# A change to a kernel

A Trainium2 kernel in raw Bass. Each change is traced through the code before it is run; then its result is given, and at the end why.

## The inputs

The reference program's inputs, by name, type and shape:

~~~text
x: float32 [4, 256, 256]
ctx_1024: float32 [4, 4096, 256]
L0_xattn_Wq1: float32 [256, 512]
L0_xattn_Wk1: float32 [256, 512]
L0_xattn_Wv1: float32 [256, 512]
L0_xattn_Wk2: float32 [256, 512]
L0_xattn_Wv2: float32 [256, 512]
L0_xattn_Wo: float32 [512, 256]
L0_xattn_bo: float32 [256]
L0_attn_ln_w: float32 [256]
L0_attn_ln_b: float32 [256]
L0_attn_r_w1: float32 [256, 128]
L0_attn_r_b1: float32 [128]
L0_attn_r_w2: float32 [128, 1]
L0_attn_r_b2: float32 [1]
L0_attn_Wq: float32 [256, 256]
L0_attn_bq: float32 [256]
L0_attn_Wk: float32 [256, 256]
L0_attn_bk: float32 [256]
L0_attn_Wv: float32 [256, 256]
L0_attn_bv: float32 [256]
L0_attn_Wo: float32 [256, 256]
L0_attn_bo: float32 [256]
L0_attn_in_w: float32 [256, 1024]
L0_attn_conv_w: float32 [512, 4]
L0_attn_conv_b: float32 [512]
L0_attn_xproj_w: float32 [512, 48]
L0_attn_dt_w: float32 [16, 512]
L0_attn_dt_b: float32 [512]
L0_attn_A_log: float32 [512, 16]
L0_attn_Dp: float32 [512]
L0_attn_out_w: float32 [512, 256]
L0_ffn_router_w: float32 [8, 256]
L0_ffn_w_gate: float32 [8, 512, 256]
L0_ffn_w_up: float32 [8, 512, 256]
L0_ffn_w_down: float32 [8, 256, 512]
~~~

## The kernel

This version passes the check below. Parts that the changes do not touch are left out, as marked.

~~~python
from contextlib import ExitStack
import numpy as np
import concourse.bass as bass
from concourse import mybir
F32 = mybir.dt.float32
F32R = mybir.dt.float32r
ALU = mybir.AluOpType
ACT = mybir.ActivationFunctionType
AX_X = mybir.AxisListType.X
P = 128
B, N1, D = 4, 256, 256
N2 = 4096
DC = D // P
QT = N1 // P
TT = B * QT
HEADS, HD = 8, 64
# ... lines 17 to 22 left out
AH, AHD = 16, 16
TOP = N1 // 4
NS = N1 - TOP
HC = P // AHD
RH = D // 2
DIN = 2 * D
CT = DIN // P
DS, DCONV = 16, 4
# ... lines 31 to 33 left out
CUBIC = 0.044715
# ... lines 35 to 53 left out
class Norm:
# ... lines 55 to 59 left out
        self.var = sb(f"{name}_var", [P, n])
# ... lines 61 to 68 left out
    def normalize(self, dve, calls, x, out):
# ... lines 70 to 77 left out
        dve.tensor_scalar(self.var[:, :], self.agg[:, :, 1], EPS, None, ALU.add).then_inc(done, 1)
# ... lines 79 to 92 left out
    def root(self, act, calls):
        act.wait_ge(self.done, calls * self.per_call + 2 * self.n + 1)
        act.activation(self.root_var[:, :], self.var[:, :], ACT.Sqrt).then_inc(self.root_done, 1)
    def tiles_done(self, calls, tiles):
        return calls * self.per_call + 2 * self.n + self.STEPS + tiles
def cross_attention(nc, x, ctxT, w, X1, ident, psum):
    wq, wk1, wk2, wv1, wv2, wo, bo = (w[n] for n in ("Wq1", "Wk1", "Wk2", "Wv1", "Wv2", "Wo", "bo"))
    ctx, sems = ExitStack(), []
    with ctx:
        def sb(name, shape, dt=F32):
            return ctx.enter_context(nc.sbuf_tensor(name, shape, dt))
        def sem(name):
            sems.append(ctx.enter_context(nc.semaphore(name)))
            return sems[-1]
        ones = sb("xa_ones", [P, P], F32R)
        ctx_hi = sb("xa_ctx_hi", [P, DC, N2], F32R)
        with nc.sbuf_tensor("xa_ctx_in", [P, DC, N2], F32) as ctx_in:
            pass
        ctx_lo = sb("xa_ctx_lo", [P, DC, N2], F32R)
        with nc.sbuf_tensor("xa_xl_T", [P, DC, B * N1], F32) as xl_T:
# ... lines 113 to 123 left out
        with nc.sbuf_tensor("xa_xl", [P, TT, D], F32) as xl:
# ... lines 125 to 177 left out
        S, M, KQ, O = psum[:, 0:4, :], psum[:, 4:6, :], psum[:, 6, :], psum[:, 7, :]
        half = (slice(0, HD), slice(HD, P))
# ... lines 180 to 212 left out
        def _(sp):
            sp.dma_start(X1[:, :, :], x.rearrange("b (t p) d -> p (b t) d", p=P)).then_inc(x_loaded, 16)
            sp.dma_start(bo_sb, bo.rearrange("(a d) -> a d", a=1).broadcast_to([P, D])).then_inc(x_loaded, 16)
            sp.dma_start(wo_sb[:, :, :], wo.rearrange("(c p) n -> p c n", p=P)).then_inc(x_loaded, 16)
# ... lines 217 to 253 left out
        def _(pool):
            pool.memset(ident[:, :], 0.0).then_inc(setup, 1)
            pool.memset(ones[:, :].bitcast(F32), 1.0).then_inc(setup, 1)
# ... lines 257 to 281 left out
            for t in range(TT):
                pool.tensor_tensor(X1[:, t, :], X1[:, t, :], bo_sb, ALU.add).then_inc(bias_added, 1)
# ... lines 284 to 293 left out
        def _(act):
# ... lines 295 to 325 left out
            def exponentials(u, j):
                n = u * HG + j
                if n >= RING:
                    act.wait_ge(pv_done, n - RING + 1)
                    act.wait_ge(summed, sums_done(n - RING))
                act.wait_ge(scores_ready, n + 1)
                nc.scalar.activation(probs[:, n % RING, :], S[:, 2 * (n % 2):2 * (n % 2) + 2, :].rearrange(
                    "p h q -> p (h q)"), ACT.Exp, scale=HD ** -0.5).then_inc(exp_done, 1)
# ... lines 334 to 371 left out
        def _(dve):
# ... lines 373 to 405 left out
            def add_probs(u, j):
                n = u * HG + j
                dve.wait_ge(exp_done, n + 1)
                if j == 1:
                    if u > 0:
                        dve.wait_ge(sums_ready, u)
                    dve.tensor_tensor(prob_sum[:, :], probs[:, (n - 1) % RING, :], probs[:, n % RING, :],
                                      ALU.add).then_inc(summed, 1)
                else:
                    dve.wait_ge(summed, sums_done(n) - 1)
                    dve.tensor_tensor(prob_sum[:, :], prob_sum[:, :], probs[:, n % RING, :],
                                      ALU.add).then_inc(summed, 1)
# ... lines 418 to 428 left out
            def add_output(b):
                dve.wait_ge(out_projected, b + 1)
                dve.tensor_tensor(X1[:, b * QT:(b + 1) * QT, :], KQ.rearrange("p (t d) -> p t d", t=QT),
                                  X1[:, b * QT:(b + 1) * QT, :], ALU.add).then_inc(x1_done, 1)
# ... lines 433 to 484 left out
        def _(pe):
# ... lines 486 to 532 left out
            def project_values(c, j, maxima):
                b, g = 2 * c // PAIRS, (j + 1) // 2
                kind = 0 if g == 0 else 1
                wv = [(wv_hi[:, kind, k, :], wv_lo[:, kind, k, :]) for k in range(DC)]
# ... lines 537 to 664 left out
            project_output(B - 1)
# ... lines 666 to 670 left out
def mixer(nc, w, X1, ident, psum):
    ctx = ExitStack()
    with ctx:
        def sb(name, shape, dt=F32):
            return ctx.enter_context(nc.sbuf_tensor(f"mx_{name}", shape, dt))
        def sem(name):
            return ctx.enter_context(nc.semaphore(f"mx_{name}"))
        NT = B * NS
        HT = NT // 2
        TH, HB, NH = TT // 2, B // 2, B * N1 // 2
        RINGS, DECAYS, LEAD = 5, 2, 2
        OWN = [s for s in range(DS) if s % 3 == 2]
        LOW = 64
        VD = AHD + 1
        def take(area, at, *dims):
# ... lines 686 to 692 stand in the diff
        b_rows = take(rows_area, 0, DS, NT)
        xs = take(rows_area, 0, TT, D)
        th = take(rows_area, 0, CT, NT)
        z = take(rows_area, 2048, 2, NH)
        inner = take(rows_area, 3072, 2, NH)
        score = take(rows_area, 4096, B * N1)
        ties = take(rows_area, 5120, TT, N1)
        xn = take(rows_area, 7168, TT, D)
        xn_T = take(rows_area, 9216, DC, B * N1)
        zt = take(rows_area, 11264, 2, 2 * NS)
        c_area = sb("c_area", [P, len(OWN) * NT])
        c_rows = take(c_area, 0, len(OWN), NT)
        e = take(c_area, 0, 2, AH, TOP)
        o = take(c_area, 2048, 2, AH, AHD)
        o_T = take(c_area, 2560, 2, DC, P)
        drive_area = sb("drive", [P, RINGS * NT])
        drive = [take(drive_area, i * NT, NT) for i in range(RINGS)]
        in_w = take(drive_area, 0, DC, 2 * DIN)
        wq = take(drive_area, 2048, DC, D)
        wk = take(drive_area, 2560, DC, D)
        wv = take(drive_area, 3072, DC, D)
        xc = sb("xc", [P, CT, NT])
        perm = take(xc[:, :, :].rearrange("p c n -> p (c n)"), 0, TT, N1)
        mixed = sb("mixed", [P, B, 2, D])
        xp = take(mixed[:, :, :, :].rearrange("p b a d -> p (b a d)"), 0, DC, B, N1)
        perm_T = sb("perm_T", [P, B, 2, N1])
        xi = sb("xi", [P, CT, B, NS + DCONV - 1])
# ... lines 720 to 725 stand in the diff
        lnw = sb("lnw", [P, D])
        lnb = sb("lnb", [P, D])
        rw1 = sb("rw1", [P, DC, RH])
        rb1 = sb("rb1", [P, 1])
        rb1_root = sb("rb1_root", [P, 1])
        rw2 = sb("rw2", [P, 1])
        rb2 = sb("rb2", [P, 1])
# ... lines 733 to 739 stand in the diff
        xproj_w = sb("xproj_w", [P, CT, RANK])
        dt_w = sb("dt_w", [DTR, DIN])
        dt_b = sb("dt_b", [P, CT])
        a_log = sb("a_log", [P, CT, DS])
        a_neg = sb("a_neg", [P, CT, DS])
        skip = sb("skip", [P, CT])
        out_w = sb("out_w", [P, CT, D])
        stats = sb("stats", [P, TT, 6])
        agg = sb("agg", [P, TT, 2])
        var = sb("var", [P, 2, TT])
# ... lines 750 to 764 left out
        ones = sb("ones", [P, P])
        before = sb("before", [P, P])
        earlier = sb("earlier", [P, QT, N1])
        columns = sb("columns", [P, N1])
        q_T = sb("q_T", [P, DC, B, TOP])
        k_T = sb("k_T", [P, DC, B, TOP])
        head_mask = sb("head_mask", [P, HC])
        k_heads = [sb(f"k_heads{i}", [P, DC, HC, TOP]) for i in range(2)]
        v2 = sb("v2", [P, B, AH // 2, 2, VD])
        top = sb("top", [P, 2, AH])
        rsum = sb("rsum", [P, 2, AH])
        probs_T = sb("probs_T", [P, 2, AH // 2, P])
        banks = [psum[:, i, :] for i in range(8)]
        decay = [psum[:, 4 + 2 * i:6 + 2 * i, :].rearrange("p a n -> p (a n)")[:, 0:NT] for i in range(DECAYS)]
        c_row = psum[:, 2:4, 0:HT]
        scratch = nc.dram_tensor("mx_scratch", (2 * DS, NT), F32, kind="Internal").ap()
        route_loaded = sem("route_loaded")
        in_loaded = sem("in_loaded")
        qkv_loaded = sem("qkv_loaded")
# ... lines 784 to 822 left out
        xp_stored = sem("xp_stored")
        perm_transposed = sem("perm_transposed")
        perm_T_stored = sem("perm_T_stored")
        inner_projected = sem("inner_projected")
# ... lines 827 to 832 stand in the diff
        conv_step = sem("conv_step")
        conv_done = sem("conv_done")
        conv_tanh = sem("conv_tanh")
        xc_done = sem("xc_done")
# ... lines 837 to 844 left out
        z_projected = sem("z_projected")
        z_tanh = sem("z_tanh")
        z_done = sem("z_done")
# ... lines 848 to 854 left out
        a_exp = sem("a_exp")
        a_ready = sem("a_ready")
        a_scored = sem("a_scored")
        top_done = sem("top_done")
        shifted = sem("shifted")
        exp_done = sem("exp_done")
        probs_transposed = sem("probs_transposed")
# ... lines 862 to 867 stand in the diff
        a_out = sem("a_out")
        attended = sem("attended")
        zeroed = sem("zeroed")
        c_spread = sem("c_spread")
# ... lines 872 to 887 left out
        def half(b):
            return slice((b % 2) * TOP, (b % 2 + 1) * TOP)
        def rest(b):
            return slice((1 - b % 2) * TOP, (2 - b % 2) * TOP)
        block = ctx.enter_context(nc.Block())
        @block.sync
        def _(sp):
            def row(v):
                return v.rearrange("(a d) -> a d", a=1).broadcast_to([P, v.shape[0]])
            chunks = "(c p) n -> p c n"
            sp.dma_start(lnw[:, :], row(w["ln_w"])).then_inc(route_loaded, 16)
            sp.dma_start(lnb[:, :], row(w["ln_b"])).then_inc(route_loaded, 16)
# ... lines 900 to 902 left out
            sp.dma_start(rb2[:, :], row(w["r_b2"])).then_inc(route_loaded, 16)
            sp.dma_start(in_w, w["in_w"].rearrange(chunks, p=P)).then_inc(in_loaded, 16)
            sp.dma_start(conv_w[:, :, :], w["conv_w"].rearrange("(c p) k -> p c k", p=P)).then_inc(conv_loaded, 16)
            sp.dma_start(conv_b[:, :], w["conv_b"]).then_inc(conv_loaded, 16)
            sp.dma_start(wq, w["Wq"].rearrange(chunks, p=P)).then_inc(qkv_loaded, 16)
            sp.dma_start(wk, w["Wk"].rearrange(chunks, p=P)).then_inc(qkv_loaded, 16)
# ... lines 909 to 915 stand in the diff
            sp.dma_start(a_log[:, :, :], w["A_log"].rearrange("(c p) k -> p c k", p=P)).then_inc(ss_loaded, 16)
            sp.dma_start(skip[:, :], w["Dp"]).then_inc(ss_loaded, 16)
            sp.dma_start(out_w[:, :, :], w["out_w"].rearrange("(c p) k -> p c k", p=P)).then_inc(ss_loaded, 16)
            sp.dma_start(wo[:, :, :], w["Wo"].rearrange(chunks, p=P)).then_inc(out_loaded, 16)
            sp.dma_start(bo[:, :], row(w["bo"])).then_inc(out_loaded, 16)
# ... lines 921 to 923 left out
            def load_b(i):
                lo, hi = GROUPS[i]
                sp.dma_start(b_rows[:, lo:hi, :].rearrange("p s n -> p (s n)"),
                             scratch[lo:hi, :].rearrange("(a s) n -> a (s n)", a=1).broadcast_to([P, (hi - lo) * NT])
# ... lines 928 to 931 left out
            sp.wait_ge(z_done, 2 * CT)
            load_b(3)
            sp.wait_ge(attended, B)
            for k, s in enumerate(OWN):
                sp.dma_start(c_rows[:, k, :], scratch[DS + s:DS + s + 1, :].broadcast_to([P, NT])
                             ).then_inc(c_loaded[k], 16)
        @block.gpsimd
        def _(pool):
            pool.memset(ones[:, :], 1.0).then_inc(consts, 1)
# ... lines 941 to 952 left out
            pool.affine_select(out=head_mask[:, :], in_=head_mask[:, :], compare_op=ALU.is_ge, fill=0.0,
                               base=0, pattern=[[-AHD, HC]], channel_multiplier=1).then_inc(masked, 1)
            pool.wait_ge(masked, 3)
            pool.affine_select(out=head_mask[:, :], in_=head_mask[:, :], compare_op=ALU.is_ge, fill=0.0,
                               base=AHD - 1, pattern=[[AHD, HC]], channel_multiplier=-1).then_inc(masked, 1)
            pool.memset(parts[:, :].bitcast(F32), 0.0).then_inc(blank, 1)
            pool.memset(pick[:, :].bitcast(F32), 0.0).then_inc(blank, 1)
# ... lines 960 to 965 stand in the diff
                if b >= 2:
                    pool.wait_ge(a_scored, b - 1)
                for c in range(DC):
                    pool.tensor_tensor(k_heads[b % 2][:, c, :, :],
                                       k_T[:, c, b, :].unsqueeze(1).broadcast_to([P, HC, TOP]),
                                       head_mask[:, :].unsqueeze(2).broadcast_to([P, HC, TOP]),
                                       ALU.mult).then_inc(k_heads_done, 1)
            for ct in range(CT):
                pool.wait_ge(delta_done, ct + 1)
                pool.tensor_tensor(dx[:, ct, :], delta[:, ct, :], xc[:, ct, :], ALU.mult).then_inc(dx_done, 1)
                if ct == 0:
                    pool.wait_ge(z_done, 2 * CT)
# ... lines 978 to 981 left out
            pool.wait_ge(dx_done, CT)
# ... lines 983 to 989 left out
            for n in range(CT * DS):
                s = n % DS
                if n + LEAD < CT * DS:
# ... lines 993 to 996 left out
                    pool.wait_ge(scanned, n + 1)
                    pool.tensor_tensor(drive[n % RINGS][:, :], drive[n % RINGS][:, :], c_rows[:, OWN.index(s), :],
                                       ALU.mult).then_inc(read_out_p, 1)
        @block.scalar
# ... lines 1001 to 1006 stand in the diff
                                     banks[t][:, 0:DC * P].rearrange("p (c q) -> p c q", c=DC),
                                     ACT.Copy).then_inc(xn_T_stored, 1)
            def store_z(h):
# ... lines 1010 to 1014 left out
                nc.scalar.activation(inner[:, h, :], banks[TH * h][:, :], ACT.Square, bias=rb1_root[:, 0:1],
                                     scale=CUBIC ** 0.5).then_inc(z_squared, 1)
            def gelu_tanh(h):
                act.wait_ge(gelu_in, h + 1)
                nc.scalar.activation(inner[:, h, :], inner[:, h, :], ACT.Tanh, scale=GELU).then_inc(tanh_done, 1)
            def add_normed(t):
                act.wait_ge(gain_ready, 2)
                act.wait_ge(scaled, t + 1)
                nc.scalar.activation(X1[:, t, :], X1[:, t, :], ACT.Identity, bias=shift[:, t:t + 1],
                                     scale=gain[:, t:t + 1]).then_inc(x1_added, 1)
# ... lines 1025 to 1038 left out
            def store_xi(n):
                ct, h = n // 2, n % 2
                act.wait_ge(inner_projected, n + 1)
                nc.scalar.activation(xi[:, ct, HB * h:HB * (h + 1), DCONV - 1:],
                                     banks[n % 2][:, 0:HT].rearrange("p (b t) -> p b t", b=HB),
                                     ACT.Copy).then_inc(xi_stored, 1)
            def conv_tanhs(ct):
                act.wait_ge(conv_done, ct + 1)
                nc.scalar.activation(th[:, ct, :], xc[:, ct, :], ACT.Tanh).then_inc(conv_tanh, 1)
            def store_qk(c):
                act.wait_ge(qkv_loaded, 16 * QKV)
                act.wait_ge(qk_projected, 2 * c + 1)
                nc.scalar.activation(q_T[:, c, :, :], banks[4 + 2 * c][:, 0:B * TOP].rearrange("p (b q) -> p b q", b=B),
                                     ACT.Identity, bias=bq[:, c:c + 1]).then_inc(qk_stored, 1)
                act.wait_ge(qk_projected, 2 * c + 2)
                nc.scalar.activation(k_T[:, c, :, :], banks[5 + 2 * c][:, 0:B * TOP].rearrange("p (b q) -> p b q", b=B),
                                     ACT.Identity, bias=bk[:, c:c + 1]).then_inc(qk_stored, 1)
            def store_v(b):
                act.wait_ge(values_ready, 2)
                act.wait_ge(v_projected, b + 1)
                for h in range(2):
# ... lines 1060 to 1091 stand in the diff
                                     ACT.Copy).then_inc(proj_stored, 1)
            def bias_steps(ct):
                for h in range(2):
                    act.wait_ge(dt_projected, 2 * ct + h + 1)
                    nc.scalar.activation(delta[:, ct, h * HT:(h + 1) * HT], banks[h][:, 0:HT], ACT.Identity,
                                         bias=dt_b[:, ct:ct + 1]).then_inc(dt_biased, 1)
            def exp_steps(ct):
                act.wait_ge(dt_abs, ct + 1)
                nc.scalar.activation(dx[:, ct, :], dx[:, ct, :], ACT.Exp, scale=-1.0).then_inc(dt_exp, 1)
            def ln_steps(ct):
                act.wait_ge(dt_exp, ct + 1)
                nc.scalar.activation(dx[:, ct, :], dx[:, ct, :], ACT.Ln, bias=1.0).then_inc(dt_ln, 1)
            def exponentials(i):
                act.wait_ge(shifted, i + 1)
                nc.scalar.activation(e[:, i, :, :], e[:, i, :, :], ACT.Exp, scale=AHD ** -0.5).then_inc(exp_done, 1)
            def store_probs_T(i):
# ... lines 1108 to 1153 stand in the diff
        @block.vector
        def _(dve):
            def normalize_tile(t):
                dve.wait_ge(scaled, t + 1)
                dve.scalar_tensor_tensor(xn[:, t, :], xs[:, t, :], rstd[:, 1, t:t + 1], lnb[:, :],
                                         ALU.mult, ALU.add).then_inc(xn_ready, 1)
# ... lines 1160 to 1165 left out
            dve.tensor_scalar(var[:, 0, :], agg[:, :, 1], EPS, None, ALU.add).then_inc(normed, 1)
            dve.tensor_scalar(var[:, 1, :], agg[:, :, 1], 1.0 + EPS, EPS * EPS, ALU.mult, ALU.add).then_inc(normed, 1)
            dve.wait_ge(route_loaded, 16 * ROUTE)
            dve.wait_ge(consts, 6)
            for h in range(2):
                dve.memset(v2[h * TOP:(h + 1) * TOP, :, :, h, AHD:VD], 1.0).then_inc(values_ready, 1)
            dve.tensor_scalar(rw2_bc[:, :], ones[:, :], rw2[:, 0:1], None, ALU.mult).then_inc(rw2_ready, 1)
            dve.tensor_scalar(rb1_root[:, :], rb1[:, :], CUBIC ** 0.5, None, ALU.mult).then_inc(bias_scaled, 1)
            for t in range(TT):
                dve.scalar_tensor_tensor(xs[:, t, :], X1[:, t, :], agg[:, t, 0:1], lnw[:, :],
                                         ALU.subtract, ALU.mult).then_inc(scaled, 1)
                if t == TH - 1:
# ... lines 1178 to 1182 left out
                    dve.scalar_tensor_tensor(factor[:, :, :], square[:, :, :], -0.5, var[:, :, :], ALU.mult,
                                             ALU.mult).then_inc(normed, 1)
                    dve.wait_ge(normed, 2 * TT + 5)
                    dve.scalar_tensor_tensor(rstd[:, :, :], factor[:, :, :], 1.5, guess[:, :, :], ALU.add,
# ... lines 1187 to 1192 left out
            dve.tensor_scalar(gain[:, :], rstd[:, 0, :], 1.0, None, ALU.add).then_inc(gain_ready, 1)
            dve.scalar_tensor_tensor(shift[:, :], agg[:, :, 0], -1.0, rstd[:, 0, :], ALU.mult,
                                     ALU.mult).then_inc(gain_ready, 1)
            def gelu_inner(h):
                dve.wait_ge(z_squared, h + 1)
                dve.wait_ge(z_stored, h + 1)
                dve.scalar_tensor_tensor(inner[:, h, :], inner[:, h, :], 1.0, z[:, h, :], ALU.add,
# ... lines 1200 to 1204 left out
            def store_scores(h):
                dve.wait_ge(scored, h + 1)
                dve.tensor_scalar(score[:, h * NH:(h + 1) * NH], banks[TH * h + 1][:, :], 0.5, rb2[:, 0:1],
                                  ALU.mult, ALU.add).then_inc(score_stored, 1)
            def rank_tokens(h):
# ... lines 1210 to 1221 left out
                for t in tiles:
                    all_scores = score[:, (t // QT) * N1:(t // QT + 1) * N1]
                    dve.wait_ge(ties_done, t + 1)
                    dve.scalar_tensor_tensor(ties[:, t, :], all_scores, score_col[:, t:t + 1],
                                             ties[:, t, :], ALU.is_gt, ALU.add).then_inc(above_done, 1)
                dve.wait_ge(above_done, TH * (h + 1))
                dve.tensor_reduce(rank[:, at], ties[:, at, :], AX_X, ALU.add).then_inc(rank_done, 1)
                dve.wait_ge(rank_done, h + 1)
                dve.tensor_scalar(other[:, at], rank[:, at], float(TOP), None, ALU.is_ge).then_inc(other_done, 1)
                dve.tensor_scalar(base[:, at], rank[:, at], float(NS), None, ALU.add).then_inc(base_done, 1)
            def place_tokens(h):
# ... lines 1233 to 1242 left out
                dve.tensor_tensor(place[:, at], diff2[:, at], base[:, at], ALU.add).then_inc(placed, 1)
# ... lines 1244 to 1248 left out
            def store_xp(b):
                dve.wait_ge(permuted, b + 1)
                dve.tensor_copy(xp[:, :, b, :], banks[(0, 1, 4, 5)[b]][:, :].rearrange("p (c q) -> p c q", c=DC)
                                ).then_inc(xp_stored, 1)
# ... lines 1253 to 1267 left out
            for at in (0, LOW):
                dve.tensor_copy(pick[at:at + RANK, :], ident[0:RANK, 0:RANK]).then_inc(pick_ready, 1)
            def convolve(ct):
                dve.wait_ge(xi_stored, 2 * ct + 2)
                out = xc[:, ct, :].rearrange("p (b t) -> p b t", b=B)
                dve.tensor_scalar(out, xi[:, ct, :, 0:NS], conv_w[:, ct, 0:1], conv_b[:, ct:ct + 1],
                                  ALU.mult, ALU.add).then_inc(conv_step, 1)
                for j in range(1, DCONV):
                    dve.wait_ge(conv_step, (DCONV - 1) * ct + j)
                    dve.scalar_tensor_tensor(out, xi[:, ct, :, j:j + NS], conv_w[:, ct, j:j + 1], out,
                                             ALU.mult, ALU.add).then_inc(
                                                 conv_step if j < DCONV - 1 else conv_done, 1)
            def gate_inputs(ct):
                dve.wait_ge(conv_tanh, ct + 1)
                dve.scalar_tensor_tensor(xc[:, ct, :], th[:, ct, :], 1.0, xc[:, ct, :], ALU.add,
                                         ALU.mult).then_inc(xc_done, 1)
            dve.wait_ge(conv_halved, 2)
            dve.wait_ge(perm_transposed, B)
# ... lines 1286 to 1293 left out
            def attend(i):
# ... lines 1295 to 1299 left out
                for c in range(DC):
                    last = dve.tensor_tensor(e[:, i, c * HC:(c + 1) * HC, :], s[c],
                                             top[:, i, c * HC:(c + 1) * HC].unsqueeze(2).broadcast_to([P, HC, TOP]),
                                             ALU.subtract)
                last.then_inc(shifted, 1)
            def gate(m):
                dve.wait_ge(z_tanh, m + 1)
                dve.scalar_tensor_tensor(
                    z_gate[:, m // 2, HB * (m % 2):HB * (m % 2 + 1), :],
                    zt[:, m % 2, :].rearrange("p (b t) -> p b t", b=HB), 1.0,
                    banks[4 + m % 2][:, 0:HT].rearrange("p (b t) -> p b t", b=HB),
                    ALU.add, ALU.mult).then_inc(z_done, 1)
            def size_steps(ct):
                dve.wait_ge(dt_biased, 2 * ct + 2)
                dve.scalar_tensor_tensor(dx[:, ct, :], delta[:, ct, :], -1.0, delta[:, ct, :], ALU.mult,
                                         ALU.max).then_inc(dt_abs, 1)
            def finish_steps(ct):
                dve.wait_ge(dt_ln, ct + 1)
# ... lines 1318 to 1368 stand in the diff
                    at = slice(h * HT, (h + 1) * HT)
                    dve.scalar_tensor_tensor(xc[:, ct, at], xc[:, ct, at], skip[:, ct:ct + 1],
                                             banks[h][:, 0:HT], ALU.mult, ALU.add).then_inc(skipped, 1)
                dve.wait_ge(skipped, 2 * ct + 2)
# ... lines 1373 to 1375 left out
            for n in range(CT * DS):
# ... lines 1377 to 1379 left out
                dve.tensor_tensor_scan(drive[n % RINGS][:, :], decay[n % DECAYS], drive[n % RINGS][:, :], 0.0,
                                       ALU.mult, ALU.add).then_inc(scanned, 1)
# ... lines 1382 to 1389 left out
            finish(CT - 1)
            for b in range(B):
                dve.wait_ge(out_projected, 2 * b + 1)
                dve.tensor_copy(mixed[:, b, 0, :], banks[4 + 2 * (b % 2)][:, 0:D]).then_inc(mixed_done, 1)
                dve.wait_ge(out_projected, 2 * b + 2)
                dve.tensor_copy(mixed[rest(b), b, 1, :], banks[5 + 2 * (b % 2)][rest(b), 0:D]).then_inc(mixed_done, 1)
            for t in range(TT):
                dve.wait_ge(scattered, t + 1)
                dve.tensor_tensor(X1[:, t, :], X1[:, t, :], banks[t % 4][:, 0:D], ALU.add).then_inc(added, 1)
        @block.tensor
        def _(pe):
            def turn_tile(t):
                pe.wait_ge(xn_ready, t + 1)
                for c in range(DC):
                    i = pe.transpose(banks[t][:, c * P:(c + 1) * P], xn[:, t, c * P:(c + 1) * P], ident[:, :])
# ... lines 1405 to 1467 left out
            def project_inner(n, xi_first):
                ct, h = n // 2, n % 2
                for d in range(DC):
                    i = pe.matmul(banks[xi_first + n % 2][:, 0:HT],
                                  in_w[:, d, (ct if xi_first == 0 else CT + ct) * P:
                                       (ct + 1 if xi_first == 0 else CT + ct + 1) * P],
                                  xp[:, d, HB * h:HB * (h + 1), 0:NS], start=(d == 0), stop=(d == DC - 1))
                return i
            def project_inputs(n):
                pe.wait_ge(xp_stored, HB * (n % 2 + 1))
# ... lines 1478 to 1480 left out
            def project_gates(m):
                if m < 2:
                    pe.wait_ge(qk_stored, 2)
                else:
                    pe.wait_ge(z_done, m - 1)
                project_inner(m, 4).then_inc(z_projected, 1)
            def project_qk(c):
                for k, (bank, weights) in enumerate(((4 + 2 * c, wq), (5 + 2 * c, wk))):
                    for d in range(DC):
                        i = pe.matmul(banks[bank][:, 0:B * TOP], weights[:, d, c * P:(c + 1) * P],
                                      xp[:, d, :, NS:N1], start=(d == 0), stop=(d == DC - 1))
                    i.then_inc(qk_projected, 1)
# ... lines 1493 to 1503 stand in the diff
                for h in range(2):
                    i = pe.matmul(banks[h][0:RANK, 0:HT], xproj_w[:, ct, :], xc[:, ct, h * HT:(h + 1) * HT],
                                  start=(ct == 0), stop=(ct == CT - 1))
                if ct == CT - 1:
                    i.then_inc(projected, 1)
            def project_steps(ct):
                pe.wait_ge(proj_stored, 2)
                for h in range(2):
                    if ct > 0:
                        pe.wait_ge(dt_biased, 2 * ct - 1 + h)
                    pe.matmul(banks[h][:, 0:HT], dt_w[:, ct * P:(ct + 1) * P],
                              proj[0:DTR, h * HT:(h + 1) * HT], start=True, stop=True).then_inc(dt_projected, 1)
            def score_heads(b):
                first = 2 if b < 2 else 0
                pe.wait_ge(k_heads_done, DC * (b + 1))
                if b < 2:
                    pe.wait_ge(v_stored, 2 * B)
                else:
                    pe.wait_ge(dt_biased, 2 * CT)
                for c in range(DC):
                    i = pe.matmul(banks[first + c][half(b), :], q_T[:, c, b, :],
                                  k_heads[b % 2][:, c, :, :].rearrange("p h k -> p (h k)"),
                                  start=True, stop=True)
                i.then_inc(a_scored, 1)
            def turn_probs(i):
# ... lines 1529 to 1546 stand in the diff
            def turn_heads(i):
# ... lines 1548 to 1560 stand in the diff
            project_inputs(0)
            permute(2)
            permute(3)
            turn_permutation(2)
            turn_permutation(3)
            for n in range(1, 2 * CT):
                project_inputs(n)
            pe.wait_ge(qkv_loaded, 16 * QKV)
            pe.wait_ge(perm_T_stored, B)
            project_qk(0)
            project_qk(1)
            pe.wait_ge(ss_loaded, 16 * SSM)
            pe.wait_ge(xi_stored, 2 * CT)
# ... lines 1574 to 1595 stand in the diff
            turn_probs(0)
# ... lines 1597 to 1607 stand in the diff
            pe.wait_ge(proj_split, 1)
            def spread_row(s):
                r = DTR + DS + s
                for h in range(2):
                    i = pe.matmul(banks[2 + h][:, 0:HT], pick[:, r:r + 1].broadcast_to([P, P]),
                                  parts[:, h * HT:(h + 1) * HT], start=True, stop=True)
                i.then_inc(c_spread, 1)
            spread_row(0)
            for n in range(CT * DS):
# ... lines 1617 to 1619 left out
                else:
                    pe.wait_ge(read_out_v, n - pool_reads(n) + 1)
                    following = n + 2 if (n + 1) % DS in OWN else n + 1
                    if following < CT * DS:
# ... lines 1624 to 1626 left out
                for h in range(2):
                    i = pe.matmul(banks[h][:, 0:HT], ident[:, :], drive[n % RINGS][:, h * HT:(h + 1) * HT],
                                  start=(s == 0), stop=(s == DS - 1))
                i.then_inc(summed, 1)
            pe.wait_ge(gated, CT)
            for b in range(B):
                for a in range(2):
# ... lines 1634 to 1636 left out
                    n = P if a == 0 else NS - P
                    for ct in range(CT):
                        i = pe.matmul(banks[4 + 2 * (b % 2) + a][m, 0:D],
                                      xc[:, ct, b * NS + a * P:b * NS + a * P + n], out_w[:, ct, :],
                                      start=(ct == 0), stop=(ct == CT - 1))
                    i.then_inc(out_projected, 1)
            for t in range(TT):
# ... lines 1644 to 1647 left out
                for a in range(2):
                    i = pe.matmul(banks[t % 4][:, 0:D], perm_T[:, b, a, (t % QT) * P:(t % QT + 1) * P],
                                  mixed[:, b, a, :], start=(a == 0), stop=(a == 1))
                i.then_inc(scattered, 1)
def experts(nc, w, X1, out, ident, banks):
    ctx = ExitStack()
    with ctx:
        def sb(name, shape, dt=F32):
            return ctx.enter_context(nc.sbuf_tensor(f"ex_{name}", shape, dt))
        def sem(name):
            return ctx.enter_context(nc.semaphore(f"ex_{name}"))
# ... lines 1659 to 1707 left out
        down_done = [sem(f"down_done{half}") for half in range(2)]
# ... lines 1709 to 1715 left out
        def _(sp):
# ... lines 1717 to 1733 left out
            for half in range(2):
                tiles = slice(half * TH, (half + 1) * TH)
                sp.wait_ge(added, (E - 1) * TT + (half + 1) * TH + OPEN)
# ... lines 1737 to 1739 left out
        def _(pool):
# ... lines 1741 to 1752 left out
            def low_parts(e, half):
                pool.wait_ge(down_done[half], e * TH + OPEN)
# ... lines 1755 to 1777 left out
        def _(act):
# ... lines 1779 to 1798 left out
            def expert(e, k, up_next, down_next):
                for n in range(GU):
                    half, c = n // HC2, n % HC2
# ... lines 1802 to 1804 left out
                    nc.scalar.activation(tanh[:, n % 2, :], banks[2 * (n % 2)][:, :], ACT.Tanh,
                                         scale=0.5).then_inc(tanh_done, 1)
                    if c == 0:
                        act.wait_ge(down_done[half], e * TH + OPEN)
# ... lines 1809 to 1821 left out
        def _(dve):
# ... lines 1823 to 1846 left out
            dve.tensor_tensor(same[:, :, :, :], same[:, :, :, :],
                              less[:, :, :].unsqueeze(1).broadcast_to([P, TT, E, E]), ALU.mult).then_inc(step, 1)
            dve.wait_ge(step, 5)
            dve.tensor_tensor(above[:, :, :, :], above[:, :, :, :], same[:, :, :, :], ALU.add).then_inc(step, 1)
            dve.wait_ge(step, 6)
            dve.tensor_reduce(rank[:, :, :], above[:, :, :, :], AX_X, ALU.add).then_inc(step, 1)
# ... lines 1853 to 1857 left out
            dve.tensor_reduce(csum[:, :], chosen[:, :, :], AX_X, ALU.add).then_inc(step, 1)
# ... lines 1859 to 1865 left out
            def pieces(e, half):
                for c in range(HC2):
# ... lines 1868 to 1870 left out
                    dve.scalar_tensor_tensor(gated[:, n % 2, :], tanh[:, n % 2, :], 1.0, banks[b][:, :],
                                             ALU.add, ALU.mult).then_inc(gated_done, 1)
# ... lines 1873 to 1876 left out
            def add(e, half):
                for t in range(half * TT // 2, (half + 1) * TT // 2):
                    dve.wait_ge(down_done[half], e * TH + t % TH + 1 + OPEN)
                    dve.scalar_tensor_tensor(X1[:, t, :], banks[4 + t % 4][:, 0:D],
                                             combine[:, t, bass.ds(e, 1)], X1[:, t, :],
                                             ALU.mult, ALU.add).then_inc(added, 1)
# ... lines 1883 to 1892 left out
        def _(pe):
# ... lines 1894 to 1922 left out
            def down(k, e, half):
                for t in range(half * TT // 2, (half + 1) * TT // 2):
                    if t == half * TT // 2:
                        pe.wait_ge(h_split, e * GU + (half + 1) * HC2 + BUFFERS)
# ... lines 1927 to 1938 left out
                    i.then_inc(down_done[half], 1)
# ... lines 1940 to 1955 left out
def program(nc, x, ctxT, xattn, attn, ffn, out):
    ctx = ExitStack()
    with ctx:
        X1 = ctx.enter_context(nc.sbuf_tensor("X1", [P, TT, D], F32))
        ident = ctx.enter_context(nc.sbuf_tensor("ident", [P, P], F32))
        psum = ctx.enter_context(nc.psum_tensor("psum", [P, 8, 512], F32))
        banks = [psum[:, i, :] for i in range(8)]
# ... lines 1963 to 1993 left out
~~~

## The check

Each version is built for the chip and then run in the instruction-level simulator with its race detector on. The run must end, and the outputs must be finite and agree with the reference within bounds. A version can fail by a data race, a semaphore race, a deadlock, NaN or inf, wrong values, a read of memory that it has not written, or a refusal by the build. The simulator fills memory that was never written with NaN and refuses most reads of bytes that still belong to an earlier tile.

## Change 1, to the kernel above

~~~diff
--- before.py
+++ after.py
@@ -686,7 +686,7 @@
             n = 1
             for d in dims:
                 n *= d
-            names = "abcd"[:len(dims)]
+            names = "abcde"[:len(dims)]
             return area[:, at:at + n].rearrange(f"p ({' '.join(names)}) -> p {' '.join(names)}",
                                                 **dict(zip(names, dims)))
         rows_area = sb("rows", [P, DS * NT])
@@ -720,6 +720,7 @@
         dx = take(xi[:, :, :, :].rearrange("p c b t -> p (c b t)"), 0, CT, NT)
         z_gate = sb("z_gate", [P, CT, B, NS])
         delta = sb("delta", [P, CT, NT])
+        xa = take(delta[:, :, :].rearrange("p c n -> p (c n)"), 2 * NT, DC, B, 2, TOP)
         proj = sb("proj", [RANK, NT])
         parts = sb("parts", [P, NT], F32R)
         pick = sb("pick", [P, RANK], F32R)
@@ -733,7 +734,8 @@
         wo = sb("wo", [P, DC, D])
         bq = sb("bq", [P, DC])
         bk = sb("bk", [P, DC])
-        bv = sb("bv", [1, D])
+        bv = sb("bv", [P, D])
+        warm = sb("warm", [P, 1])
         bo = sb("bo", [P, D])
         conv_w = sb("conv_w", [P, CT, DCONV])
         conv_b = sb("conv_b", [P, CT])
@@ -827,6 +829,7 @@
         xi_stored = sem("xi_stored")
         qk_projected = sem("qk_projected")
         qk_stored = sem("qk_stored")
+        xa_stored = sem("xa_stored")
         k_heads_done = sem("k_heads_done")
         v_projected = sem("v_projected")
         v_stored = sem("v_stored")
@@ -862,6 +865,7 @@
         probs_T_stored = sem("probs_T_stored")
         o_ready = sem("o_ready")
         rsum_done = sem("rsum_done")
+        o_scaled = sem("o_scaled")
         o_stored = sem("o_stored")
         o_transposed = sem("o_transposed")
         o_T_stored = sem("o_T_stored")
@@ -909,7 +913,7 @@
             sp.dma_start(wv, w["Wv"].rearrange(chunks, p=P)).then_inc(qkv_loaded, 16)
             sp.dma_start(bq[:, :], w["bq"]).then_inc(qkv_loaded, 16)
             sp.dma_start(bk[:, :], w["bk"]).then_inc(qkv_loaded, 16)
-            sp.dma_start(bv[:, :], w["bv"].rearrange("(a d) -> a d", a=1)).then_inc(qkv_loaded, 16)
+            sp.dma_start(bv[:, :], row(w["bv"])).then_inc(qkv_loaded, 16)
             sp.dma_start(xproj_w[:, :, :], w["xproj_w"].rearrange("(c p) k -> p c k", p=P)).then_inc(ss_loaded, 16)
             sp.dma_start(dt_w[:, :], w["dt_w"]).then_inc(ss_loaded, 16)
             sp.dma_start(dt_b[:, :], w["dt_b"]).then_inc(ss_loaded, 16)
@@ -960,6 +964,10 @@
             pool.wait_ge(conv_loaded, 32)
             pool.tensor_scalar(conv_w[:, :, :], conv_w[:, :, :], 0.5, None, ALU.mult).then_inc(conv_halved, 1)
             pool.tensor_scalar(conv_b[:, :], conv_b[:, :], 0.5, None, ALU.mult).then_inc(conv_halved, 1)
+            for b in range(B):
+                pool.wait_ge(xp_stored, b + 1)
+                for twice in range(2):
+                    pool.tensor_copy(xa[:, :, b, twice, :], xp[:, :, b, NS:N1]).then_inc(xa_stored, 1)
             pool.wait_ge(masked, 4)
             pool.wait_ge(qk_stored, 2 * DC)
             for b in range(B):
@@ -1001,6 +1009,7 @@
         def _(act):
             act.wait_ge(normed, 2 * TT + 2)
             nc.scalar.activation(root_var[:, :, :], var[:, :, :], ACT.Sqrt).then_inc(root_done, 1)
+            nc.scalar.activation(warm[:, :], var[:, 0, 0:1], ACT.Tanh)
             def store_xn_T(t):
                 act.wait_ge(xn_transposed, t + 1)
                 nc.scalar.activation(xn_T[:, :, t * P:(t + 1) * P],
@@ -1060,32 +1069,33 @@
                     at = slice(h * TOP, (h + 1) * TOP)
                     nc.scalar.activation(v2[at, b, :, h, 0:AHD], banks[2 + b % 2][at, 0:D].rearrange(
                         "p (a h e) -> p a h e", a=AH // 2, h=2)[:, :, h, :], ACT.Copy).then_inc(v_stored, 1)
+            def z_tanhs(m):
+                act.wait_ge(z_projected, m + 1)
+                if m >= 2:
+                    act.wait_ge(z_done, m - 1)
+                nc.scalar.activation(zt[:, m % 2, :], banks[4 + m % 2][:, 0:HT], ACT.Tanh, scale=0.5).then_inc(z_tanh, 1)
             for b in range(HB):
                 store_perm_T(b)
             store_xi(0)
             for b in range(HB, B):
                 store_perm_T(b)
-            for n in range(1, 2 * CT - 1):
+            for n in range(1, 5):
                 store_xi(n)
             conv_tanhs(0)
-            store_xi(2 * CT - 1)
+            for n in range(5, 2 * CT):
+                store_xi(n)
+            conv_tanhs(1)
             store_qk(0)
-            conv_tanhs(1)
             store_qk(1)
             store_v(0)
+            conv_tanhs(2)
             store_v(1)
+            store_v(2)
+            store_v(3)
             act.wait_ge(ss_loaded, 16 * SSM)
             nc.scalar.activation(a_neg[:, :, :], a_log[:, :, :], ACT.Exp).then_inc(a_exp, 1)
-            conv_tanhs(2)
-            store_v(2)
-            store_v(3)
-            def z_tanhs(m):
-                act.wait_ge(z_projected, m + 1)
-                if m >= 2:
-                    act.wait_ge(z_done, m - 1)
-                nc.scalar.activation(zt[:, m % 2, :], banks[4 + m % 2][:, 0:HT], ACT.Tanh, scale=0.5).then_inc(z_tanh, 1)
+            conv_tanhs(3)
             z_tanhs(0)
-            conv_tanhs(3)
             act.wait_ge(projected, 1)
             for h in range(2):
                 nc.scalar.activation(proj[:, h * HT:(h + 1) * HT], banks[h][0:RANK, 0:HT],
@@ -1108,46 +1118,47 @@
                 for n in range(2):
                     act.wait_ge(probs_transposed, 2 * i + n + 1)
                     nc.scalar.activation(probs_T[:, i, 4 * n:4 * n + 4, :],
-                                         banks[6 + n][:, :].rearrange("p (a q) -> p a q", a=4),
+                                         banks[(6, 0)[i] + n][:, :].rearrange("p (a q) -> p a q", a=4),
                                          ACT.Copy).then_inc(probs_T_stored, 1)
             def store_o_T(i):
                 act.wait_ge(o_transposed, i + 1)
-                nc.scalar.activation(o_T[:, i, :, :], banks[7][:, 0:DC * P].rearrange(
+                nc.scalar.activation(o_T[:, i, :, :], banks[(7, 1)[i]][:, 0:DC * P].rearrange(
                     "p (c q) -> p c q", c=DC), ACT.Copy).then_inc(o_T_stored, 1)
+            exponentials(0)
             z_tanhs(1)
             bias_steps(0)
-            exponentials(0)
+            z_tanhs(2)
             bias_steps(1)
-            z_tanhs(2)
-            bias_steps(2)
             exp_steps(0)
             z_tanhs(3)
-            bias_steps(3)
+            bias_steps(2)
             exp_steps(1)
             z_tanhs(4)
+            bias_steps(3)
             exp_steps(2)
-            store_probs_T(0)
-            exp_steps(3)
-            z_tanhs(5)
-            exponentials(1)
-            z_tanhs(6)
             act.wait_ge(blank, 2)
             nc.scalar.activation(parts[0:RANK, :], proj[:, :], ACT.Copy).then_inc(proj_hi_done, 1)
+            exp_steps(3)
+            store_probs_T(0)
+            exponentials(1)
+            z_tanhs(5)
+            for ct in range(CT):
+                ln_steps(ct)
+            store_probs_T(1)
+            z_tanhs(6)
             store_o_T(0)
             z_tanhs(7)
-            store_probs_T(1)
-            for ct in range(CT):
-                ln_steps(ct)
             store_o_T(1)
             act.wait_ge(a_ready, 1)
             act.wait_ge(delta_done, 1)
-            act.wait_ge(zeroed, 1)
             for n in range(CT * DS):
                 ct, s = n // DS, n % DS
                 if s == 0 and ct > 0:
                     act.wait_ge(delta_done, ct + 1)
                 if n >= DECAYS:
                     act.wait_ge(scanned, n - DECAYS + 1)
+                else:
+                    act.wait_ge(zeroed, DECAYS)
                 nc.scalar.activation(decay[n % DECAYS].rearrange("p (b t) -> p b t", b=B)[:, :, 1:NS],
                                      delta[:, ct, :].rearrange("p (b t) -> p b t", b=B)[:, :, 1:NS], ACT.Exp,
                                      scale=a_neg[:, ct, s:s + 1]).then_inc(decay_done, 1)
@@ -1318,51 +1329,56 @@
                 dve.scalar_tensor_tensor(delta[:, ct, :], delta[:, ct, :], 0.0, dx[:, ct, :],
                                          ALU.max, ALU.add).then_inc(delta_done, 1)
             def normalize_heads(i):
-                heads = banks[6][:, 0:AH * VD].rearrange("p (h e) -> p h e", h=AH)
+                heads = banks[(6, 0)[i]][:, 0:AH * VD].rearrange("p (h e) -> p h e", h=AH)
                 dve.wait_ge(o_ready, i + 1)
                 dve.reciprocal(rsum[:, i, :], heads[:, :, AHD]).then_inc(rsum_done, 1)
                 dve.wait_ge(rsum_done, i + 1)
                 dve.tensor_tensor(o[:, i, :, :], heads[:, :, 0:AHD],
-                                  rsum[:, i, :].unsqueeze(2).broadcast_to([P, AH, AHD]), ALU.mult).then_inc(o_stored, 1)
+                                  rsum[:, i, :].unsqueeze(2).broadcast_to([P, AH, AHD]), ALU.mult).then_inc(o_scaled, 1)
+                dve.wait_ge(o_scaled, i + 1)
+                flat = o[:, i, :, :].rearrange("p h e -> p (h e)")
+                dve.tensor_tensor(flat, flat, bv[:, :], ALU.add).then_inc(o_stored, 1)
             def add_attended(i):
                 dve.wait_ge(a_out, i + 1)
                 dve.wait_ge(out_loaded, 32)
                 if i == 0:
                     dve.wait_ge(z_projected, 2 * CT)
                 for b in range(2 * i, 2 * i + 2):
-                    dve.tensor_tensor(mixed[half(b), b, 1, :], banks[7][half(b), 0:D], bo[half(b), :],
+                    dve.tensor_tensor(mixed[half(b), b, 1, :], banks[(7, 1)[i]][half(b), 0:D], bo[half(b), :],
                                       ALU.add).then_inc(attended, 1)
+            def zero_starts(i):
+                dve.memset(decay[i].rearrange("p (b t) -> p b t", b=B)[:, :, 0:1], 0.0).then_inc(zeroed, 1)
             attend(0)
             gate(0)
+            dve.wait_ge(a_exp, 1)
+            dve.tensor_scalar(a_neg[:, :, :], a_neg[:, :, :], -1.0, None, ALU.mult).then_inc(a_ready, 1)
+            gate(1)
             size_steps(0)
-            gate(1)
+            gate(2)
             size_steps(1)
-            gate(2)
+            gate(3)
             size_steps(2)
-            gate(3)
+            gate(4)
             size_steps(3)
             attend(1)
-            gate(4)
-            gate(5)
-            normalize_heads(0)
-            dve.wait_ge(a_exp, 1)
-            dve.tensor_scalar(a_neg[:, :, :], a_neg[:, :, :], -1.0, None, ALU.mult).then_inc(a_ready, 1)
-            gate(6)
             dve.wait_ge(proj_hi_done, 1)
             dve.tensor_tensor(parts[LOW:LOW + RANK, :], proj[:, :], parts[0:RANK, :].bitcast(F32),
                               ALU.subtract).then_inc(proj_split, 1)
-            gate(7)
-            add_attended(0)
+            gate(5)
+            normalize_heads(0)
             finish_steps(0)
-            normalize_heads(1)
             finish_steps(1)
             finish_steps(2)
             finish_steps(3)
+            gate(6)
+            normalize_heads(1)
+            add_attended(0)
+            dve.wait_ge(attended, 2)
+            zero_starts(1)
+            gate(7)
+            dve.wait_ge(z_done, 2 * CT)
+            zero_starts(0)
             add_attended(1)
-            dve.wait_ge(attended, B)
-            for i in range(DECAYS):
-                last = dve.memset(decay[i].rearrange("p (b t) -> p b t", b=B)[:, :, 0:1], 0.0)
-            last.then_inc(zeroed, 1)
             def finish(ct):
                 dve.wait_ge(summed, DS * (ct + 1))
                 for h in range(2):
@@ -1493,11 +1509,11 @@
             def project_values(b):
                 if b >= 2:
                     pe.wait_ge(v_stored, 2 * (b - 1))
-                for h in range(2):
-                    out = banks[2 + b % 2][h * TOP:(h + 1) * TOP, 0:D]
-                    for d in range(DC):
-                        pe.matmul(out, xp[:, d, b, NS:N1], wv[:, d, :], start=(d == 0), stop=False)
-                    i = pe.matmul(out, ones[0:1, 0:TOP], bv[:, :], start=False, stop=True)
+                if b == 0:
+                    pe.wait_ge(xa_stored, 2 * B)
+                for d in range(DC):
+                    i = pe.matmul(banks[2 + b % 2][:, 0:D], xa[:, d, b, :, :].rearrange("p a q -> p (a q)"),
+                                  wv[:, d, :], start=(d == 0), stop=(d == DC - 1))
                 i.then_inc(v_projected, 1)
             def project_states(ct):
                 pe.wait_ge(xc_done, ct + 1)
@@ -1529,18 +1545,16 @@
                 pe.wait_ge(exp_done, i + 1)
                 flat = e[:, i, :, :].rearrange("p h k -> p (h k)")
                 for n in range(2):
-                    if i == 1:
-                        pe.wait_ge((o_stored, attended)[n], (1, 2)[n])
                     for a in range(4):
                         pair = 4 * n + a
-                        last = pe.transpose(banks[6 + n][:, a * P:(a + 1) * P],
+                        last = pe.transpose(banks[(6, 0)[i] + n][:, a * P:(a + 1) * P],
                                             flat[:, pair * P:(pair + 1) * P], ident[:, :])
                     last.then_inc(probs_transposed, 1)
             def weigh_values(i):
                 pe.wait_ge(probs_T_stored, 2 * i + 2)
                 for b in range(2 * i, 2 * i + 2):
                     for pair in range(AH // 2):
-                        last = pe.matmul(banks[6][half(b), pair * 2 * VD:(pair + 1) * 2 * VD],
+                        last = pe.matmul(banks[(6, 0)[i]][half(b), pair * 2 * VD:(pair + 1) * 2 * VD],
                                          probs_T[:, i, pair, half(b)],
                                          v2[:, b, pair, :, :].rearrange("p h e -> p (h e)"), start=True, stop=True)
                 last.then_inc(o_ready, 1)
@@ -1548,13 +1562,13 @@
                 pe.wait_ge(o_stored, i + 1)
                 flat = o[:, i, :, :].rearrange("p h e -> p (h e)")
                 for c in range(DC):
-                    last = pe.transpose(banks[7][:, c * P:(c + 1) * P], flat[:, c * P:(c + 1) * P], ident[:, :])
+                    last = pe.transpose(banks[(7, 1)[i]][:, c * P:(c + 1) * P], flat[:, c * P:(c + 1) * P], ident[:, :])
                 last.then_inc(o_transposed, 1)
             def project_attended(i):
                 pe.wait_ge(o_T_stored, i + 1)
                 pe.wait_ge(out_loaded, 32)
                 for c in range(DC):
-                    last = pe.matmul(banks[7][:, 0:D], o_T[:, i, c, :], wo[:, c, :],
+                    last = pe.matmul(banks[(7, 1)[i]][:, 0:D], o_T[:, i, c, :], wo[:, c, :],
                                      start=(c == 0), stop=(c == DC - 1))
                 last.then_inc(a_out, 1)
             pe.wait_ge(in_loaded, 16)
@@ -1574,22 +1588,22 @@
             project_states(0)
             project_values(0)
             project_values(1)
-            project_states(1)
             project_values(2)
             project_values(3)
+            project_states(1)
             score_heads(0)
             score_heads(1)
             project_states(2)
             project_gates(0)
+            project_states(3)
             project_gates(1)
-            project_states(3)
             project_steps(0)
+            project_gates(2)
             project_steps(1)
-            project_gates(2)
+            project_gates(3)
             project_steps(2)
-            project_gates(3)
+            project_gates(4)
             project_steps(3)
-            project_gates(4)
             score_heads(2)
             score_heads(3)
             pe.wait_ge(qk_stored, 2 * DC)
@@ -1597,11 +1611,11 @@
             project_gates(5)
             weigh_values(0)
             project_gates(6)
+            turn_probs(1)
             turn_heads(0)
+            weigh_values(1)
+            project_attended(0)
             project_gates(7)
-            project_attended(0)
-            turn_probs(1)
-            weigh_values(1)
             turn_heads(1)
             project_attended(1)
             pe.wait_ge(pick_ready, 2)
~~~

### Trace

1. Hunks in order.
   - `take` names: five letters instead of four.
   - `xa`: a view of `delta` at 2*NT, dims DC,B,2,TOP.
   - `bv` becomes [P, D]; `warm` [P, 1] is new.
   - New semaphores `xa_stored` and `o_scaled`.
   - SP broadcasts `bv` by `row`.
   - Pool copies `xp` into `xa`, twice per batch.
   - ACT adds a Tanh into `warm`, and reorders its xi, conv, qk, v, z, bias, exp, ln and probs work.
   - `store_probs_T`, `store_o_T`, `normalize_heads`, `turn_probs`, `weigh_values`, `turn_heads`, `project_attended` and `add_attended` use banks 6,7 for i=0 and 0,1 for i=1.
   - DVE adds the `bv` add and `zero_starts`, and reorders.
   - PE `project_values` becomes two matmuls per batch; the PE order changes.

2. Shapes and space. NT = 4*192 = 768, so `delta` has 3072 columns. `xa` takes 2*4*2*64 = 1024 columns, 1536 to 2559, inside `delta` rows 2 and 3. `bv` at [1, D] already held 1024 bytes on every partition, so its growth costs nothing. `warm` costs a few bytes. No space sum is needed.

3. Who orders `xa`? Pool waits `xp_stored, b + 1`, then increments `xa_stored` twice per batch, 8 in all. PE waits `xa_stored, 2 * B` = 8, the full count, so every copy has landed. The next writer of those columns is `bias_steps(2)` on ACT. ACT has by then passed `act.wait_ge(v_projected, b + 1)` with b = 3, hence after the last matmul that reads `xa`. Pool also reads `xp`, which aliases `mixed`. The first write of `mixed` is `add_attended(0)` after `a_out`, which PE raises after its own `xa_stored` wait. Both overlaps are ordered.

4. Is the new value matmul right? The stationary operand `xa[:, d, b, :, :]` flattens to 128 columns, the 64 tokens twice. The output is 128 partitions by 256 columns of bank 2 or 3, 1 KiB. `store_v` reads `at` = rows 0:64 and 64:128, each holding the tokens. For b = 2, `v_stored` must reach 2 (both halves of batch 0); for b = 3, 4. The start flag is on d = 0 only.

5. The bias left the values. Since the weights divided by `rsum` sum to one, adding `bv` after the division gives the same result. `o` flattens as head*16 + e, the order of the 256 columns of `bv`. The in-place add waits `o_scaled, i + 1`, and `turn_heads` waits `o_stored`, now raised by the add. Is `bv` loaded before DVE reads it? `o_ready` comes from PE after `pe.wait_ge(qkv_loaded, 16 * QKV)`; the number of DMAs is unchanged. Loaded in time.

6. `warm` reads `var` after `normed` reaches 2*TT+2, when both `var` rows are written, and nothing reads `warm`. No printed line rewrites `var`; lines 1178 to 1182 are left out.

7. Banks 0 and 1 for i=1. Their last earlier users are `project_steps` (read by `bias_steps`) and `score_heads(2)`, `(3)`, which wait `dt_biased, 2 * CT` = 8. `attend(1)` reads the scores; its exact lines are left out. `turn_probs(1)` waits `exp_done` 2, which follows `shifted` 2, after `attend(1)` on DVE.
   Then `weigh_values(1)` writes bank 0 after `probs_T_stored` 4. `turn_heads(1)` writes bank 1 after `o_stored` 2, and `project_attended(1)` rewrites bank 1 after `o_T_stored` 2. The dropped waits on `o_stored` and `attended` guarded banks 6 and 7, which i=1 no longer uses.

8. After that the scan sums go to banks 0 and 1. Could the first `ident` matmul overwrite bank 1 while `add_attended(1)` reads it? For n = 0, s = 0 is not in OWN, so PE waits `read_out_v` of at least 1. That name's increment is in left-out lines, but the scan whose result it concerns sits behind `add_attended(1)` on DVE. The Trainium skill's PSUM page calls the VectorE queue strict FIFO and says an attached increment fires on completion; the removed `dve.wait_ge(attended, B)` is therefore not needed here. SP keeps its own `attended, B` wait before `c_rows` overwrites `e`, `o` and `o_T`.

9. Decay zeroing. decay[1] is banks 6,7: `zero_starts(1)` follows `attended` 2. That implies PE and ACT have finished i=0 in bank 7, and DVE's read of bank 6 came before `o_stored` 1. decay[0] is banks 4,5: `zero_starts(0)` follows `z_done` 8, hence all gates, tanhs and gate matmuls. ACT waits `zeroed, DECAYS` = 2 for n = 0 and 1, the sum of both increments, so their order does not matter.

10. Deadlock, first stretch. ACT stores xi 0 to 4, and conv_tanhs(0) needs convolve(0), which needs xi 2. All xi are stored before conv_tanhs(1). store_v(0) needs `xc_done` 1 via PE states(0): conv_tanh 1 suffices. conv_tanhs(2) before store_v(1) needs convolve(2), with xi 6 present and tanh 2 given. values(2) and (3) need v_stored 2 and 4. states(1) needs tanh 2. score_heads(0) needs v_stored 8, which precedes no later need of PE, and `k_heads_done` 2 from Pool after `qk_stored` 4. Pool's new wait on `xp_stored` stands before k_heads and depends on routing, which the printed later Pool lines do not feed.

11. Middle stretch. exponentials(0) needs attend(0), the first DVE item. z_tanhs(1) needs gates(1), after states(3), for which conv_tanhs(3) is already issued.
    gates(2) needs z_done 1; steps(1) needs dt_biased 1, 2; gates(3) needs z_done 2; steps(2) needs dt_biased 3, 4; gates(4) needs z_done 3; steps(3) needs dt_biased 5, 6.
    DVE runs gate(0), gate(1), size 0, gate(2), size 1, gate(3), size 2, gate(4), size 3; ACT supplies tanh 2 to 5 and bias pairs ahead of each. exp_steps(3) needs size 3, after gate(4) with z_tanh 5. No cycle.

12. Last stretch. store_probs_T(0) needs turn_probs(0): met by exp_done 1 and `qk_stored` 4. gates(5) needs z_done 4. ln_steps precede DVE's finish_steps. gates(6) needs z_done 5, from gate(4). turn_probs(1) needs exponentials(1), issued before z_tanhs(5). turn_heads(0) needs normalize_heads(0), after gate(5) with z_tanh 6. project_attended(0) needs store_o_T(0), after z_tanhs(6). gates(7) needs z_done 6.
    `add_attended(0)` waits `z_projected` 8, which PE reaches without gate(7). z_tanhs(7) then precedes store_o_T(1), and normalize_heads(1) precedes add_attended(0). All advance.

13. Same-bank timing in that stretch: DVE reads bank 0 in normalize_heads(1) while PE works on 7 and 5. ACT tanh and DVE gate of one m are ordered by `z_tanh`, and zt reuse by `z_done, m - 1`. Pool's earlier `dx` writes wait `delta_done`, raised after `dx` was read. Its hidden drive writes sit behind `z_done` 8 in the printed order. No overlap found.

14. Weighing: no printed line gives a fault. The riskiest new access is `xa` inside `delta`, closed by ACT's `v_projected` wait before `bias_steps(2)`; next is bank 1 passing to the scan sums, closed by DVE order and `read_out_v`. What remains is in left-out lines. The forecast is that the version passes.

Verdict before the run: it passes the check (chance of passing: 85 in 100).

### Result

The version passed the check. It also gave the right result on a Trainium2 chip.

## Why change 1 passed

A near version failed with a data race:

~~~text
PsumBankConflict: PSUM bank conflict (core 0): Activation WRITE(psum) and the earlier DVE READ(psum) both use PSUM bank 5, partitions 0-31, and nothing orders them: the earlier instruction is DVE instruction #970 and engine Activation is only synchronized with DVE instructions through #969.
[cut]
~~~

From that version to this one:

~~~diff
--- before.py
+++ after.py
@@ -1159,5 +1159,5 @@
                     act.wait_ge(scanned, n - DECAYS + 1)
                 else:
-                    act.wait_ge(zeroed, n + 1)
+                    act.wait_ge(zeroed, DECAYS)
                 nc.scalar.activation(decay[n % DECAYS].rearrange("p (b t) -> p b t", b=B)[:, :, 1:NS],
                                      delta[:, ct, :].rearrange("p (b t) -> p b t", b=B)[:, :, 1:NS], ACT.Exp,
~~~

The most fragile place is the hand-over of PSUM banks 4 and 5 from the z gates to `decay[0]`. DVE issues `zero_starts(1)`, then `gate(7)`, which reads `banks[4 + m % 2]`, bank 5, then `zero_starts(0)` after `dve.wait_ge(z_done, 2 * CT)`. The first increment of `zeroed` therefore comes from `zero_starts(1)`, which concerns banks 6 and 7.

ACT's first Exp writes `decay[0]`. No other printed wait puts it behind `gate(7)`: `delta_done` 1 and ACT's last `o_transposed` 2 both rest on DVE work issued before that gate.

The near version waited `n + 1`, so for n = 0 a value of 1 sufficed. Its message fits: ACT write, earlier DVE read, bank 5, ordered only through #969. #969 is likely the memset of `zero_starts(1)` and #970 likely `gate(7)`, the next DVE instruction.

`act.wait_ge(zeroed, DECAYS)` demands 2. The second increment is raised only after `z_done` 8, so every gate read has finished before ACT writes either decay buffer.

The rule is in the message and in the Trainium skill's PSUM page: two engines on one bank and quadrant need an order. The code supplies it. The passing version also ran correctly on a chip; no chip run of the near version is shown.

The trace in hindsight. The forecast was right. Step 9 decided it: "ACT waits `zeroed, DECAYS` = 2 for n = 0 and 1, the sum of both increments". It closes exactly the hole of the near version, although step 14 ranked `xa` and bank 1 as riskier.

Step 5 is wrong in one wording: `rsum` holds the reciprocal of the sum, so the code multiplies by `rsum` and does not divide by it; the argument about `bv` stands.

Step 8 rested partly on left-out lines, for `pool_reads` and the increment of `read_out_v`. Steps 6, 7 and 13 each touched left-out lines as well, and step 10 took the DVE order of `convolve` and `gate_inputs` from lines not printed. The pass settles these doubts for the simulator's check: no race on bank 1, no deadlock in the order, and `var` and the scores usable as assumed. The right result on the chip is a separate observation.

To carry over. When one semaphore counts the clearing of several buffers, compare the order of the increments with the order in which the consumer uses the buffers. If the clears run in another order, as `zero_starts(1)` before `zero_starts(0)`, a wait of `n + 1` does not stand for buffer n, and the buffer cleared last needs the full count.
